# A change to a kernel

A Trainium2 kernel in raw Bass. Each change is traced through the code before it is run; then its result is given, and at the end why.

## The inputs

From the reference program:

~~~python
kernel_name = 'mk_xattn_ffn_d1_seqx_r8_817af8'
~~~

The reference program's inputs, by name, type and shape:

~~~text
x: float32 [8, 256, 128]
ctx_1024: float32 [8, 256, 128]
L0_xattn_Wi_w: float32 [8, 384]
L0_xattn_Wi_b: float32 [8]
L0_xattn_Wf_w: float32 [8, 384]
L0_xattn_Wf_b: float32 [8]
L0_xattn_gn_w: float32 [128]
L0_xattn_gn_b: float32 [128]
L0_ffn_router_w: float32 [128, 8]
L0_ffn_w1: float32 [8, 128, 128]
L0_ffn_w2: float32 [8, 128, 128]
L0_ffn_shared_gate_up: float32 [128, 256]
L0_ffn_shared_down: float32 [128, 128]
L0_ffn_shared_gate_w: float32 [128, 1]
~~~

## The kernel

This version passes the check below. Parts that the changes do not touch are left out, as marked.

~~~python
import numpy as np
from contextlib import ExitStack
import concourse.bass as bass
from concourse import mybir
B, S, D = 8, 256, 128
H, HD = 8, 16
E = 8
P = 128
C = 64
NT = B * S // P
TPB = S // P
NC = S // C
VW = HD + 1
HW = H * VW
BH = B * H
GRP = 4
NG = NT // GRP
HB = B // 2
HR = HB * H
EPS = 1e-5
NEG = -1e30
K_ID, K_BLK, K_TRI, K_IOTA, K_ONE, K_EPS, K_HALF = 0, 128, 136, 200, 208, 209, 210
K_MASK = K_HALF + 16
K_COLS = K_MASK + H * VW
def xattn_moe(nc, x_d, ctx_d, wi_d, wf_d, bi_d, bf_d, gnw_d, gnb_d, router_d, gate_d, w1_d, w2_d, gu_d,
              down_d, const_d, sel_d, m_scratch, out_d):
    f32, f16, u32 = mybir.dt.float32, mybir.dt.float16, mybir.dt.uint32
    ALU, ACT, AX = mybir.AluOpType, mybir.ActivationFunctionType, mybir.AxisListType
    ctx = ExitStack()
    with ctx:
        def sb(name, shape, dt=f32):
            return ctx.enter_context(nc.sbuf_tensor(name, shape, dt))
        def sem(name):
            return ctx.enter_context(nc.semaphore(name))
# ... lines 35 to 43 left out
        kT2 = sb("kT2", [P, 2, B * S], f16)
# ... lines 45 to 53 left out
        w1 = sb("w1", [P, E + 2, D])
        w12 = sb("w12", [P, 2, E + 2, D], f16)
# ... lines 56 to 76 left out
        T_G, T_EM, T_WQ, T_WK = 0, 2, 4, 6
# ... lines 78 to 95 left out
        x2 = sb("x2", [P, 2, TPB, D])
# ... lines 97 to 116 left out
        yT = sb("yT", [P, S])
        ob = sb("ob", [P, 2, TPB, D])
        ident = const[:, K_ID:K_ID + P]
        blk8 = const[:, K_BLK:K_BLK + H]
# ... lines 121 to 125 left out
        bank = [ctx.enter_context(nc.psum_tensor(f"bank{i}", [P, 512], f32)) for i in range(8)]
        pS = bank[0:2]
        pP, pC, pY = bank[2], bank[3], bank[4]
        pH = bank[5:7]
        pB = bank[7]
        pX = pS[1]
        consts_in, gatew_in, gn_in, ffn_in = sem("consts_in"), sem("gatew_in"), sem("gn_in"), sem("ffn_in")
        x_in = [sem(f"x_in{g}") for g in range(NG)]
        ctx_in = [sem(f"ctx_in{g}") for g in range(NG)]
        m_out, m_in, q_in, out_done = sem("m_out"), [sem("m_in0"), sem("m_in1")], \
            [sem("q_in0"), sem("q_in1")], [sem("out_done0"), sem("out_done1")]
        zeros_set, ones_set = sem("zeros_set"), sem("ones_set")
        var1_ready, rstd1_ready, q_ready = sem("var1_ready"), sem("rstd1_ready"), sem("q_ready")
        qT_done, kT_done, qT_hi, kT_hi, qT_lo, kT_lo = (sem(n) for n in (
            "qT_done", "kT_done", "qT_hi", "kT_hi", "qT_lo", "kT_lo"))
        qT_copied = sem("qT_copied")
        v_hi, v_lo = sem("v_hi"), sem("v_lo")
        wgT_done, wg_split = sem("wgT_done"), sem("wg_split")
        gates_done, gtok_ready, gateT_done = sem("gates_done"), sem("gtok_ready"), sem("gateT_done")
        abs_ready, ln_ready, act_chain = sem("abs_ready"), sem("ln_ready"), sem("act_chain")
        m_ready, negR_ready, md_ready, fac_ready = sem("m_ready"), sem("negR_ready"), sem("md_ready"), \
            sem("fac_ready")
        tokT_done, tok_ready = sem("tokT_done"), sem("tok_ready")
        w1_hi, w1_lo = sem("w1_hi"), sem("w1_lo")
        dve_chain, pool_chain = sem("dve_chain"), sem("pool_chain")
        expo0_ready = sem("expo0_ready")
        kw_ready, expo_ready, decay_ready, xg_ready = sem("kw_ready"), sem("expo_ready"), \
            sem("decay_ready"), sem("xg_ready")
        scores_done, ct_ready, ct_hi, ct_lo = sem("scores_done"), sem("ct_ready"), sem("ct_hi"), sem("ct_lo")
        state_done, cst_ready, intra_done, inter_done, y_ready = sem("state_done"), sem("cst_ready"), \
            sem("intra_done"), sem("inter_done"), sem("y_ready")
        vc_ready, back_copied, cT_hi = sem("vc_ready"), sem("back_copied"), sem("cT_hi")
        yw_ready, sq_ready, ve_ready, rstd_ready = sem("yw_ready"), sem("sq_ready"), sem("ve_ready"), \
            sem("rstd_ready")
        x2_ready, ve2_ready, rs2_ready, xn_ready = sem("x2_ready"), sem("ve2_ready"), sem("rs2_ready"), \
            sem("xn_ready")
        xnT_done, xnT_hi, xnT_lo = sem("xnT_done"), sem("xnT_hi"), sem("xnT_lo")
        logits_done, lg_ready, lm_ready, ex_ready, comb_ready = sem("logits_done"), sem("lg_ready"), \
            sem("lm_ready"), sem("ex_ready"), sem("comb_ready")
        combT_done, cT_ready = sem("combT_done"), sem("cT_ready")
        hid_done, cb_done, silu_ready, hc_ready, down_done = sem("hid_done"), sem("cb_done"), \
            sem("silu_ready"), sem("hc_ready"), sem("down_done")
        yT_ready, back_done, ob_ready = sem("yT_ready"), sem("back_done"), \
            sem("ob_ready")
        x_v = x_d.rearrange("b (t p) d -> p (b t) d", p=P)
        c_v = ctx_d.rearrange("b (t p) d -> p (b t) d", p=P)
        o_v = out_d.rearrange("b (t p) d -> p (b t) d", p=P)
        HSESS = E // 2 + 1
        block = ctx.enter_context(nc.Block())
        def store(sp, b):
            sp.wait_ge(ob_ready, b + 1)
            sp.dma_start(o_v[:, b * TPB:(b + 1) * TPB, :], ob[:, b % 2]).then_inc(out_done[b % 2], 16)
        def normalise(dve, g):
            dve.wait_ge(rstd1_ready, g + 1)
            for t in range(g * GRP, (g + 1) * GRP):
                ins = nc.vector.tensor_scalar(q[:, t], xs[:, t], mv1[:, t, 0:1], rs1[:, t:t + 1],
                                              ALU.subtract, ALU.mult)
            ins.then_inc(q_ready, 1)
        def m_copy(eng, hf):
            r = slice(hf * HR, (hf + 1) * HR)
            eng.wait_ge(m_ready, hf + 1)
            eng.dma_start(m_scratch[:, r, :].rearrange("n r i -> r n i"),
                          mm[r, :].rearrange("r (n i) -> r n i", n=NC)).then_inc(m_out, 16)
        def m_rows(eng, b):
            if b >= 2:
                eng.wait_ge(decay_ready, b - 1)
            for half in range(2):
                src = m_scratch[half::2, b * H:(b + 1) * H, :].rearrange("(o t) h i -> o t (h i)", o=1)\
                    .to_broadcast([C, TPB, H * C])
                eng.dma_start(mb[half * C:(half + 1) * C, b % 2].rearrange("p t h i -> p t (h i)"),
                              src).then_inc(m_in[b % 2], 16)
        def mask_tile(eng, b, t):
            return eng.tensor_tensor(
                dd[:, b % 2, t], tri.rearrange("p (o i) -> p o i", o=1).to_broadcast([P, H, C]),
                tok[:, T_G + t, b, :].rearrange("p (h o) -> p h o", o=1).to_broadcast([P, H, C]), ALU.add)
        def minus_m(eng, k, ts):
            ddf = dd[:, k, ts].rearrange("p t h i -> p (t h i)")
            return eng.tensor_tensor(ddf, ddf, mb[:, k, ts].rearrange("p t h i -> p (t h i)"), ALU.subtract)
        def ct_low(eng, k):
            return eng.tensor_tensor(
                ct2[:, k, 1].rearrange("p t h i -> p (t h i)"), ct[:, k].rearrange("p t h i -> p (t h i)"),
                ct2[:, k, 0].rearrange("p t h i -> p (t h i)"), ALU.subtract)
        QBANK = (bank[0], bank[1], bank[5], bank[5])
        CBANK = (bank[2], bank[3], bank[2], bank[6])
        @block.sync
        def _(sp):
            def tiles(g):
                a = g * GRP
                sp.dma_start(xs[:, a:a + GRP, :], x_v[:, a:a + GRP, :]).then_inc(x_in[g], 16)
                sp.dma_start(cx[:, a:a + GRP, :], c_v[:, a:a + GRP, :]).then_inc(ctx_in[g], 16)
            tiles(0)
            sp.dma_start(const[:, :], const_d).then_inc(consts_in, 16)
            tiles(1)
            sp.dma_start(wg[0:H, :], wi_d).then_inc(gatew_in, 16)
            sp.dma_start(wg[H:2 * H, :], wf_d).then_inc(gatew_in, 16)
            sp.dma_start(bi[:, :], bi_d).then_inc(gatew_in, 16)
            sp.dma_start(bf[:, :], bf_d).then_inc(gatew_in, 16)
            tiles(2)
            tiles(3)
            sp.dma_start(gnw[:, :], gnw_d).then_inc(gn_in, 16)
            sp.dma_start(gnb[:, :], gnb_d).then_inc(gn_in, 16)
            def q_planes(b):
                g = b * TPB // GRP
                sp.wait_ge(zeros_set, 2)
                sp.wait_ge(qT_hi, g + 1)
                sp.wait_ge(qT_lo, g + 1)
                if b >= 2:
                    sp.wait_ge(scores_done, TPB * (b - 1))
                for h in range(H):
                    r = slice(h * HD, (h + 1) * HD)
                    sp.dma_start(qblk[r, b % 2, :, h, :], qT2[r, :, b * S:(b + 1) * S])\
                        .then_inc(q_in[b % 2], 16)
            q_planes(0)
            q_planes(1)
            sp.dma_start(w1[:, 0:E, :], w1_d.rearrange("e d f -> d e f")).then_inc(ffn_in, 16)
            sp.dma_start(w1[:, E:E + 2, :], gu_d.rearrange("d (g f) -> d g f", g=2)).then_inc(ffn_in, 16)
            sp.dma_start(w2[:, 0:E, :], w2_d.rearrange("e f d -> f e d")).then_inc(ffn_in, 16)
            sp.dma_start(w2[:, E, :], down_d).then_inc(ffn_in, 16)
            sp.dma_start(wr[:, 0:E], router_d).then_inc(ffn_in, 16)
            sp.dma_start(wr[:, E:E + 1], gate_d).then_inc(ffn_in, 16)
            sp.dma_start(sel[:, :, :], sel_d).then_inc(ffn_in, 16)
            for b in range(B):
                if b == 1:
                    m_copy(sp, 1)
                if b + 2 < B:
                    if b + 2 == HB:
                        sp.wait_ge(m_out, 32)
                    m_rows(sp, b + 2)
                    q_planes(b + 2)
                if b >= 2:
                    store(sp, b - 2)
            for b in range(B - 2, B):
                store(sp, b)
            for k in range(2):
                sp.wait_ge(out_done[k], 16 * (B // 2))
        @block.gpsimd
        def _(pool):
            G = nc.gpsimd
# ... lines 264 to 269 left out
            G.memset(qblk[:, 1].rearrange("p a h s -> p (a h s)").bitcast(f32), 0.0).then_inc(zeros_set, 1)
            pool.wait_ge(consts_in, 16)
            def inverse_root(g):
                pool.wait_ge(var1_ready, g + 1)
                s = slice(g * GRP, (g + 1) * GRP)
                G.tensor_tensor(rs1[:, s], ve1[:, s], neghalf[:, 0:GRP], ALU.pow).then_inc(rstd1_ready, 1)
            def values_low(g):
                pool.wait_ge(v_hi, g + 1)
                a = slice(g * GRP, (g + 1) * GRP)
                G.tensor_tensor(v2[:, 1, a, :, 0:HD], vc[:, a].rearrange("p t (h d) -> p t h d", h=H),
                                v2[:, 0, a, :, 0:HD], ALU.subtract).then_inc(v_lo, 1)
            def masked_g(b):
                if b >= 2:
                    pool.wait_ge(ct_ready, TPB * (b - 1))
                if b == HB:
                    pool.wait_ge(tok_ready, 2)
                for t in range(TPB if b >= 1 else 1):
                    ins = mask_tile(G, b, t)
                ins.then_inc(pool_chain, 1)
            def exponent(b):
                k = b % 2
                pool.wait_ge(pool_chain, b + 1)
                pool.wait_ge(m_in[k], 32 * (b // 2 + 1))
                minus_m(G, k, slice(0, TPB if b >= 1 else 1)).then_inc(expo_ready, 1)
            def weighted_values(b):
                k = b % 2
                pool.wait_ge(vc_ready, b * TPB // GRP + 1)
                if b >= 2:
                    pool.wait_ge(state_done, b - 1)
                for v in range(4):
                    a = b * TPB + (1 if v == 3 else 0)
                    G.tensor_tensor(
                        kw[:, k, v, :, 0:HD], vc[:, a].rearrange("p (h d) -> p h d", h=H),
                        tok[:, T_WK + v, b, :].rearrange("p (h o) -> p h o", o=1).to_broadcast([P, H, HD]),
                        ALU.mult)
                G.tensor_copy(kw[:, k, :, :, HD], tok[:, T_WK:T_WK + 4, b, :]).then_inc(kw_ready, 1)
            def residual_bias(b):
                if b >= 2:
                    pool.wait_ge(x2_ready, b - 1)
                for t in range(TPB):
                    ins = G.tensor_tensor(xg[:, b % 2, t], xs[:, b * TPB + t], gnb[:, :], ALU.add)
                ins.then_inc(xg_ready, 1)
            def times_weight(b):
                pool.wait_ge(y_ready, b + 1)
                if b >= 1:
                    pool.wait_ge(x2_ready, b)
                G.tensor_tensor(yw[:, :, :].rearrange("p t (h d) -> p t h d", h=H), y[:, :, :, 0:HD],
                                gnw[:, :].rearrange("p (o h d) -> p o h d", o=1, h=H)
                                .to_broadcast([P, TPB, H, HD]), ALU.mult).then_inc(yw_ready, 1)
            def head_root(b):
                pool.wait_ge(ve_ready, b + 1)
                G.tensor_tensor(rstd[:, :], ve[:, :], neghalf, ALU.pow).then_inc(rstd_ready, 1)
            def token_root(b):
                pool.wait_ge(ve2_ready, b + 1)
                G.tensor_tensor(rs2[:, :], ve2[:, :], neghalf[:, 0:TPB], ALU.pow).then_inc(rs2_ready, 1)
            def finish(b):
                pool.wait_ge(back_copied, b + 1)
                G.tensor_tensor(ob[:, b % 2], ob[:, b % 2], x2[:, b % 2], ALU.add).then_inc(ob_ready, 1)
            inverse_root(0)
            inverse_root(1)
            inverse_root(2)
            pool.wait_ge(gn_in, 32)
            residual_bias(0)
            pool.wait_ge(tok_ready, 1)
            masked_g(0)
            weighted_values(0)
            exponent(0)
            inverse_root(3)
            masked_g(1)
            values_low(0)
            exponent(1)
            weighted_values(1)
            times_weight(0)
            head_root(0)
            residual_bias(1)
            pool.wait_ge(w1_hi, 1)
            G.tensor_tensor(w12[:, 1], w1[:, :, :], w12[:, 0], ALU.subtract).then_inc(w1_lo, 1)
            token_root(0)
            masked_g(2)
            exponent(2)
            values_low(1)
            weighted_values(2)
            for b in range(1, B):
                if b + 2 < B:
                    masked_g(b + 2)
                    exponent(b + 2)
                times_weight(b)
                if b + 1 < B:
                    residual_bias(b + 1)
                head_root(b)
                if b >= 2:
                    finish(b - 2)
                if b + 2 < B:
                    weighted_values(b + 2)
                token_root(b)
                if b % 2 == 0 and b // 2 + 1 < NG:
                    values_low(b // 2 + 1)
            for b in range(B - 2, B):
                finish(b)
        @block.scalar
        def _(act):
            A = nc.scalar
            A.preload_act_table_set("natural_log_exp_and_others")
            def values_high(g):
                act.wait_ge(vc_ready, g + 1)
                a = slice(g * GRP, (g + 1) * GRP)
                A.copy(v2[:, 0, a, :, 0:HD], vc[:, a].rearrange("p t (h d) -> p t h d", h=H)).then_inc(v_hi, 1)
            def ctx_high(g):
                s = slice(g * GRP * P, (g + 1) * GRP * P)
                act.wait_ge(kT_done, g + 1)
                A.copy(kT2[:, 0, s], CBANK[g][:, :]).then_inc(kT_hi, 1)
            def q_high(g):
                s = slice(g * GRP * P, (g + 1) * GRP * P)
                act.wait_ge(qT_done, g + 1)
                A.copy(qT2[:, 0, s], QBANK[g][:, :]).then_inc(qT_hi, 1)
            def q_copy(g):
                s = slice(g * GRP * P, (g + 1) * GRP * P)
                act.wait_ge(qT_lo, g + 1)
                A.copy(qT[:, s], QBANK[g][:, :]).then_inc(qT_copied, 1)
            def softplus(hf):
                r = slice(hf * HR, (hf + 1) * HR)
                act.wait_ge(gatew_in, 64)
                act.wait_ge(gateT_done, hf + 1)
                A.activation(absf[r, :], bank[6][r, S:2 * S], ACT.Abs, bias=bf[r, :]).then_inc(abs_ready, 1)
                act.wait_ge(abs_ready, hf + 1)
                A.activation(ef[r, :], absf[r, :], ACT.Exp, scale=-1.0).then_inc(act_chain, 1)
                act.wait_ge(act_chain, hf + 1)
                A.activation(lf[r, :], ef[r, :], ACT.Ln, bias=one[r, :]).then_inc(ln_ready, 1)
            def factors(hf):
                r = slice(hf * HR, (hf + 1) * HR)
                act.wait_ge(negR_ready, hf + 1)
                for n in range(NC - 1):
                    A.activation(wk[r, n, 0:(n + 1) * C], gg[r, 0:(n + 1) * C], ACT.Exp,
                                 bias=negR[r, n:n + 1])
                    A.activation(wq[r, (n + 1) * C:(n + 2) * C], mm[r, (n + 1) * C:(n + 2) * C],
                                 ACT.Exp, bias=mm[r, (n + 1) * C - 1:(n + 1) * C], scale=-1.0)
                act.wait_ge(md_ready, hf + 1)
                A.activation(em[r, :], md[r, :], ACT.Exp, scale=-1.0).then_inc(fac_ready, 1)
            def decay(b):
                act.wait_ge(expo_ready, b + 1)
                if b == 0:
                    act.wait_ge(expo0_ready, 1)
                f = dd[:, b % 2].rearrange("p t h i -> p (t h i)")
                A.activation(f, f, ACT.Exp).then_inc(decay_ready, 1)
            def ct_high(b):
                k = b % 2
                act.wait_ge(ct_ready, TPB * (b + 1))
                if b >= 2:
                    act.wait_ge(intra_done, TPB * (b - 1))
                A.copy(ct2[:, k, 0].rearrange("p t h i -> p (t h i)"),
                       ct[:, k].rearrange("p t h i -> p (t h i)")).then_inc(ct_hi, 1)
            def xn_high(b):
                act.wait_ge(xnT_done, b + 1)
                A.copy(xnT2[:, 0], pX[:, 0:S]).then_inc(xnT_hi, 1)
            def router_exp(b):
                act.wait_ge(lm_ready, b + 1)
                A.activation(ex[:, :, :], lm[:, :, :], ACT.Exp).then_inc(ex_ready, 1)
            def silu(b, s):
                n = HSESS * b + s
                act.wait_ge(hid_done, n + 1)
                if n >= 2:
                    act.wait_ge(hc_ready, n - 1)
                w = 2 * S if s < HSESS - 1 else S
                A.activation(hh[:, n % 2].rearrange("p e s -> p (e s)")[:, 0:w], pH[n % 2][:, 0:w],
                             ACT.Silu).then_inc(silu_ready, 1)
# ... lines 435 to 441 left out
            softplus(0)
            m_copy(act, 0)
            factors(0)
            act.wait_ge(m_out, 16)
            m_rows(act, 0)
            m_rows(act, 1)
            q_high(2)
            ctx_high(3)
            decay(0)
            act.wait_ge(ones_set, 6)
            values_high(0)
            q_copy(2)
            ct_high(0)
            decay(1)
            q_high(3)
            def cT_high(b):
                act.wait_ge(combT_done, b + 1)
                A.copy(cT2[0:E + 1, :], pX[0:E + 1, S:2 * S]).then_inc(cT_hi, 1)
            def experts_sum(b):
                act.wait_ge(down_done, HSESS * (b + 1))
                A.copy(yT[:, :], pY[:, 0:S]).then_inc(yT_ready, 1)
            def back_copy(b):
                act.wait_ge(back_done, b + 1)
                if b >= 2:
                    act.wait_ge(out_done[b % 2], 16 * (b // 2))
                A.copy(ob[:, b % 2].rearrange("p t d -> p (t d)"), pY[:, 0:S]).then_inc(back_copied, 1)
            def square(b):
                act.wait_ge(y_ready, b + 1)
                A.activation(sq[:, :, :], y[:, :, :, 0:HD].rearrange("p t h d -> p (t h) d"), ACT.Square)\
                    .then_inc(sq_ready, 1)
            square(0)
            ct_high(1)
            q_copy(3)
            act.wait_ge(ffn_in, 16 * 7)
            A.copy(w12[:, 0], w1[:, :, :]).then_inc(w1_hi, 1)
            values_high(1)
            softplus(1)
            factors(1)
            xn_high(0)
            decay(2)
            for b in range(1, B + 1):
                f = b - 1
                if f >= 1:
                    experts_sum(f - 1)
                if b < B:
                    square(b)
                router_exp(f)
                A.preload_act_table_set("silu_and_others")
                if f >= 1:
                    back_copy(f - 1)
                silu(f, 0)
                cT_high(f)
                silu(f, 1)
                if b + 1 < B:
                    ct_high(b + 1)
                silu(f, 2)
                if b % 2 == 0 and b // 2 + 1 < NG:
                    values_high(b // 2 + 1)
                silu(f, 3)
                silu(f, 4)
                if b < B:
                    A.preload_act_table_set("natural_log_exp_and_others")
                    xn_high(b)
                if b + 2 < B:
                    decay(b + 2)
            experts_sum(B - 1)
            back_copy(B - 1)
        @block.tensor
        def _(pe):
            PAIR = ((0, 0), (1, 0), (0, 1))
            pe.wait_ge(consts_in, 16)
            def turn_ctx(g):
                pe.wait_ge(ctx_in[g], 16)
                for t in range(GRP):
                    ins = pe.transpose(CBANK[g][:, t * P:(t + 1) * P], cx[:, g * GRP + t], ident)
                ins.then_inc(kT_done, 1)
            def turn_q(g):
                pe.wait_ge(q_ready, g + 1)
                for t in range(GRP):
                    ins = pe.transpose(QBANK[g][:, t * P:(t + 1) * P], q[:, g * GRP + t, :], ident)
                ins.then_inc(qT_done, 1)
            def gates(g):
                pe.wait_ge(qT_lo, g + 1)
                pe.wait_ge(kT_lo, g + 1)
                for t in range(g * GRP, (g + 1) * GRP):
                    o = bank[4][:, t * 16:(t + 1) * 16]
                    s = slice(t * P, (t + 1) * P)
                    for j, src in enumerate((qT2, kT2)):
                        for i, (u, v) in enumerate(PAIR):
                            ins = pe.matmul(o, src[:, u, s], wg2[:, v, j],
                                            start=(i + j == 0), stop=(i == 2 and j == 1))
                return ins
            def turn_gates(hf):
                n = hf + 1
                pe.wait_ge(gtok_ready, n)
                for i in range(2):
                    for t in range(TPB):
                        ins = pe.transpose(bank[6][0:n * HR, (i * TPB + t) * P:(i * TPB + t + 1) * P],
                                           gtok[:, i, t, 0:n * HB].rearrange("p b h -> p (b h)"), ident)
                ins.then_inc(gateT_done, 1)
            def turn_factors(hf):
                r = slice(hf * HR, (hf + 1) * HR)
                pe.wait_ge(fac_ready, hf + 1)
                pe.wait_ge(md_ready, hf + 1)
                if hf:
                    pe.wait_ge(tok_ready, hf)
                parts = [gg[r, 0:P], gg[r, P:S], em[r, 0:P], em[r, P:S], wq[r, 0:P], wq[r, P:S],
                         wk[r, 0, 0:P], wk[r, 1, 0:P], wk[r, 2, 0:P], wk[r, 2, P:S]]
                for i, part in enumerate(parts):
                    ins = pe.transpose(bank[7][:, i * HR:(i + 1) * HR], part, ident[r, r])
                ins.then_inc(tokT_done, 1)
            def scores(b, t):
                k = b % 2
                pe.wait_ge(q_in[k], 16 * H * (b // 2 + 1))
                if b == 0:
                    pe.wait_ge(qT_copied, t + 1)
                if b >= 1:
                    pe.wait_ge(ct_ready, TPB * (b - 1) + t + 1)
                for i, (u, v) in enumerate(PAIR):
                    for half in range(2):
                        n = 2 * t + half
                        a = b * S + n * C
                        ins = pe.matmul(pS[t][half * C:(half + 1) * C, :], kT2[:, u, a:a + C],
                                        qblk[:, k, v, :, n * C:(n + 1) * C],
                                        start=(i == 0), stop=(i == 2))
                ins.then_inc(scores_done, 1)
            def states(b):
                k = b % 2
                pe.wait_ge(kw_ready, b + 1)
                if b >= 1:
                    pe.wait_ge(y_ready, b)
                pe.matmul(pC[:, 0:3 * HW], cx[:, b * TPB], kw[:, k, 0:3].rearrange("p n h v -> p (n h v)"),
                          start=True, stop=False)
                pe.matmul(pC[:, 2 * HW:3 * HW], cx[:, b * TPB + 1], kw[:, k, 3].rearrange("p h v -> p (h v)"),
                          start=False, stop=True).then_inc(state_done, 1)
            def intra(b, t, hs):
                k = b % 2
                if t == 0 and hs[0] == 0:
                    pe.wait_ge(ct_lo, b + 1)
                    pe.wait_ge(v_lo, b * TPB // GRP + 1)
                    if b >= 1:
                        pe.wait_ge(y_ready, b)
                for h in hs:
                    for i, (u, v) in enumerate(PAIR):
                        for half in range(2):
                            r = slice(half * C, (half + 1) * C)
                            ins = pe.matmul(pP[r, t * HW + h * VW:t * HW + (h + 1) * VW],
                                            ct2[r, k, u, t, h, :], v2[r, v, b * TPB + t, h, :],
                                            start=(i == 0), stop=(i == 2))
                if hs[-1] == H - 1:
                    ins.then_inc(intra_done, 1)
            LOW, HIGH = range(H // 2), range(H // 2, H)
            def inter(b):
                k = b % 2
                pe.wait_ge(cst_ready, b + 1)
                for n in range(1, NC):
                    t, half = n // 2, n % 2
                    a = b * S + n * C
                    ins = pe.matmul(pC[half * C:(half + 1) * C, t * HW:(t + 1) * HW], qT[:, a:a + C],
                                    cst[:, k, n - 1].rearrange("p h v -> p (h v)"), start=True, stop=True)
                ins.then_inc(inter_done, 1)
            def xn_turn(b):
                pe.wait_ge(xn_ready, b + 1)
                pe.wait_ge(ct_ready, TPB * min(b + 2, B))
                for t in range(TPB):
                    ins = pe.transpose(pX[:, t * P:(t + 1) * P], xn[:, t], ident)
                ins.then_inc(xnT_done, 1)
            def logits(b):
                pe.wait_ge(xnT_lo, b + 1)
                for t in range(TPB):
                    s = slice(t * P, (t + 1) * P)
                    for i, (u, v) in enumerate(PAIR):
                        ins = pe.matmul(pX[:, S + t * (E + 1):S + (t + 1) * (E + 1)], xnT2[:, u, s], wr2[:, v],
                                        start=(i == 0), stop=(i == 2))
                ins.then_inc(logits_done, 1)
            def comb_turn(b):
                pe.wait_ge(comb_ready, b + 1)
                for t in range(TPB):
                    ins = pe.transpose(pX[0:E + 1, S + t * P:S + (t + 1) * P], comb[:, t], ident)
                ins.then_inc(combT_done, 1)
            def hidden(b, s):
                n = HSESS * b + s
                if n >= 2:
                    pe.wait_ge(silu_ready, n - 1)
                    if (n - 2) % HSESS == HSESS - 1:
                        pe.wait_ge(hc_ready, n - 1)
                for j in range(2):
                    for i, (u, v) in enumerate(PAIR):
                        ins = pe.matmul(pH[n % 2][:, j * S:(j + 1) * S], w12[:, u, 2 * s + j], xnT2[:, v],
                                        start=(i == 0), stop=(i == 2))
                ins.then_inc(hid_done, 1)
            def weights(b, s):
                n = HSESS * b + s
                if s == 0:
                    pe.wait_ge(cT_ready, b + 1)
                if n >= 1:
                    pe.wait_ge(hc_ready, n)
                for j in range(2 if s < HSESS - 1 else 1):
                    ins = pe.matmul(pB[:, j * S:(j + 1) * S], sel[:, 2 * s + j], cT2[:, :],
                                    start=True, stop=True)
                ins.then_inc(cb_done, 1)
            def down(b, s):
                n = HSESS * b + s
                pe.wait_ge(hc_ready, n + 1)
                if s == 0 and b >= 1:
                    pe.wait_ge(back_copied, b)
                for j in range(2 if s < HSESS - 1 else 1):
                    e = 2 * s + j
                    ins = pe.matmul(pY[:, 0:S], w2[:, e], hc[:, n % 2, j], start=(e == 0), stop=(e == E))
                ins.then_inc(down_done, 1)
            def back(b):
                pe.wait_ge(yT_ready, b + 1)
                for t in range(TPB):
                    ins = pe.transpose(pY[:, t * P:(t + 1) * P], yT[:, t * P:(t + 1) * P], ident)
                ins.then_inc(back_done, 1)
            turn_ctx(0)
            turn_q(0)
            turn_ctx(1)
            pe.wait_ge(gatew_in, 64)
            for i in range(3):
                ins = pe.transpose(bank[5][:, i * 16:(i + 1) * 16], wg[:, i * D:(i + 1) * D],
                                   ident[0:2 * H, 0:2 * H])
            ins.then_inc(wgT_done, 1)
            turn_q(1)
            pe.wait_ge(kT_lo, 1)
            turn_ctx(2)
            pe.wait_ge(wg_split, 1)
            gates(0)
            gates(1).then_inc(gates_done, 1)
            turn_gates(0)
            scores(0, 0)
            scores(0, 1)
            turn_factors(0)
            turn_q(2)
            turn_ctx(3)
            states(0)
            scores(1, 0)
            scores(1, 1)
            inter(0)
            intra(0, 0, range(H))
            intra(0, 1, range(H))
            pe.wait_ge(qT_copied, 3)
            turn_q(3)
            states(1)
            gates(2)
            gates(3).then_inc(gates_done, 1)
            turn_gates(1)
            inter(1)
            intra(1, 0, range(H))
            xn_turn(0)
            intra(1, 1, range(H))
            turn_factors(1)
            logits(0)
            pe.wait_ge(w1_lo, 1)
            pe.wait_ge(qT_copied, NG)
            for b in range(1, B + 1):
                f = b - 1
                ahead = b + 1 < B
                hidden(f, 0)
                hidden(f, 1)
                if f >= 1:
                    back(f - 1)
                if ahead:
                    scores(b + 1, 0)
                comb_turn(f)
                if ahead:
                    states(b + 1)
                hidden(f, 2)
                if b == 1:
                    pe.wait_ge(tok_ready, 2)
                weights(f, 0)
                if ahead:
                    scores(b + 1, 1)
                weights(f, 1)
                down(f, 0)
                hidden(f, 3)
                weights(f, 2)
                down(f, 1)
                if ahead:
                    inter(b + 1)
                weights(f, 3)
                down(f, 2)
                if ahead:
                    intra(b + 1, 0, LOW)
                hidden(f, 4)
                if b < B:
                    xn_turn(b)
                if ahead:
                    intra(b + 1, 0, HIGH)
                weights(f, 4)
                down(f, 3)
                if ahead:
                    intra(b + 1, 1, LOW)
                down(f, 4)
                if ahead:
                    intra(b + 1, 1, HIGH)
                if b < B:
# ... lines 739 to 741 left out
        def _(dve):
            V = nc.vector
            chain = [0]
            def step(ins):
                chain[0] += 1
                ins.then_inc(dve_chain, 1)
                return chain[0]
            def settle(n=None):
                dve.wait_ge(dve_chain, chain[0] if n is None else n)
            def link(ins):
                step(ins)
                settle()
            def over(ap, n):
                m = ap.shape[1]
                return ap.rearrange("p (m o) -> p m o", o=1).to_broadcast([ap.shape[0], m, n])
            def stats(g):
                dve.wait_ge(x_in[g], 16)
                for t in range(g * GRP, (g + 1) * GRP):
                    ins = step(V.bn_stats(st1[:, t], xs[:, t]))
                return ins
            def moments(g, n):
                settle(n)
                for t in range(g * GRP, (g + 1) * GRP):
                    step(V.bn_aggr(mv1[:, t], st1[:, t]))
                settle()
                s = slice(g * GRP, (g + 1) * GRP)
                V.tensor_scalar(ve1[:, s], mv1[:, s, 1], EPS, None, ALU.add).then_inc(var1_ready, 1)
            def ctx_low(g):
                s = slice(g * GRP * P, (g + 1) * GRP * P)
                dve.wait_ge(kT_hi, g + 1)
                V.tensor_tensor(kT2[:, 1, s], CBANK[g][:, :], kT2[:, 0, s], ALU.subtract).then_inc(kT_lo, 1)
            def q_low(g):
                s = slice(g * GRP * P, (g + 1) * GRP * P)
                dve.wait_ge(qT_hi, g + 1)
                V.tensor_tensor(qT2[:, 1, s], QBANK[g][:, :], qT2[:, 0, s], ALU.subtract)\
                    .then_inc(qT_lo, 1)
            def gate_tokens(hf):
                dve.wait_ge(gates_done, hf + 1)
                src = bank[4][:, 0:2 * H * NT].rearrange("p (b t g h) -> p b t g h", b=B, t=TPB, g=2)
                bs = slice(hf * HB, (hf + 1) * HB)
                for i in range(2):
                    for t in range(TPB):
                        ins = V.tensor_copy(gtok[:, i, t, bs], src[:, bs, t, i, :])
                ins.then_inc(gtok_ready, 1)
            def gate_rows(hf):
                r = slice(hf * HR, (hf + 1) * HR)
                gi, gf = bank[6][r, 0:S], bank[6][r, S:2 * S]
                dve.wait_ge(abs_ready, hf + 1)
                dve.wait_ge(gatew_in, 64)
                link(V.tensor_scalar(mf[r, :], gf, bf[r, :], 0.0, ALU.add, ALU.min))
                dve.wait_ge(ln_ready, hf + 1)
                link(V.tensor_tensor_scan(csum[r, :], mf[r, :], lf[r, :], 0.0, ALU.add, ALU.subtract))
                link(V.scalar_tensor_tensor(gg[r, :], gi, bi[r, :], csum[r, :], ALU.add, ALU.subtract))
                V.tensor_tensor_scan(mm[r, :], gg[r, :], gg[r, :], -3e38, ALU.max, ALU.max)\
                    .then_inc(m_ready, 1)
                dve.wait_ge(m_ready, hf + 1)
                V.tensor_scalar(negR[r, :], mm[r, C - 1::C], -1.0, None, ALU.mult).then_inc(negR_ready, 1)
                V.tensor_tensor(md[r, :], csum[r, :], mm[r, :], ALU.add).then_inc(md_ready, 1)
            def token_factors(hf):
                dve.wait_ge(tokT_done, hf + 1)
                V.tensor_copy(tok[:, :, hf * HB:(hf + 1) * HB].rearrange("p i b h -> p i (b h)"),
                              bank[7][:, 0:10 * HR].rearrange("p (i r) -> p i r", i=10)).then_inc(tok_ready, 1)
                dve.wait_ge(tok_ready, hf + 1)
            def centre(g):
                dve.wait_ge(ctx_in[g], 16)
                hs, a = slice(g * GRP * H, (g + 1) * GRP * H), slice(g * GRP, (g + 1) * GRP)
                x = cx[:, a].rearrange("p t (h d) -> p (t h) d", h=H)
                link(V.tensor_reduce(vsum[:, hs], x, AX.X, ALU.add))
                V.scalar_tensor_tensor(vc[:, a].rearrange("p t (h d) -> p (t h) d", h=H), over(vsum[:, hs], HD),
                                       -1.0 / HD, x, ALU.mult, ALU.add).then_inc(vc_ready, 1)
            V.memset(qblk[:, 0].rearrange("p a h s -> p (a h s)").bitcast(f32), 0.0).then_inc(zeros_set, 1)
            moments(0, stats(0))
# ... lines 814 to 822 left out
            link(V.tensor_copy(wg2[:, 0], wgs[:, :, :]))
            V.tensor_tensor(wg2[:, 1], wgs[:, :, :], wg2[:, 0], ALU.subtract).then_inc(wg_split, 1)
            ctx_low(1)
            q_low(1)
# ... lines 827 to 841 left out
            def scores_decay(b, t):
                k = b % 2
                dve.wait_ge(decay_ready, b + 1)
                dve.wait_ge(scores_done, TPB * b + t + 1)
                V.scalar_tensor_tensor(ct[:, k, t].rearrange("p h i -> p (h i)"), pS[t][:, :],
                                       HD ** -0.5, dd[:, k, t].rearrange("p h i -> p (h i)"),
                                       ALU.mult, ALU.mult).then_inc(ct_ready, 1)
            def states(b):
                dve.wait_ge(state_done, b + 1)
                if b >= 2:
                    dve.wait_ge(inter_done, b - 1)
                V.tensor_tensor(cst[:, b % 2].rearrange("p n h v -> p n (h v)"),
                                pC[:, 0:3 * HW].rearrange("p (n m) -> p n m", n=3),
                                mask.rearrange("p (o m) -> p o m", o=1).to_broadcast([P, 3, HW]),
                                ALU.mult).then_inc(cst_ready, 1)
            def sums(b):
# ... lines 858 to 863 left out
                V.tensor_tensor(y[:, :].rearrange("p t h v -> p (t h v)"), pP[:, 0:2 * HW],
                                ti[:, :].rearrange("p t h v -> p (t h v)"), ALU.add).then_inc(y_ready, 1)
            def variance(b):
                dve.wait_ge(sq_ready, b + 1)
                link(V.tensor_reduce(vs[:, :], sq[:, :, :], AX.X, ALU.add))
                V.scalar_tensor_tensor(ve[:, :], vs[:, :], 1.0 / HD, den2[:, :, :].rearrange("p t h -> p (t h)"),
                                       ALU.mult, ALU.add).then_inc(ve_ready, 1)
            def group_norm(b):
                k = b % 2
                dve.wait_ge(rstd_ready, b + 1)
                dve.wait_ge(yw_ready, b + 1)
                dve.wait_ge(xg_ready, b + 1)
                if b >= 2:
                    dve.wait_ge(ob_ready, b - 1)
                link(V.tensor_tensor(yn[:, :, :].rearrange("p t (h d) -> p (t h) d", h=H),
                                     yw[:, :, :].rearrange("p t (h d) -> p (t h) d", h=H),
                                     over(rstd[:, :], HD), ALU.mult))
                V.tensor_tensor(x2[:, k], yn[:, :, :], xg[:, k], ALU.add).then_inc(x2_ready, 1)
                dve.wait_ge(x2_ready, b + 1)
                for t in range(TPB):
                    step(V.bn_stats(st2[:, t], x2[:, k, t]))
                settle()
                for t in range(TPB):
                    step(V.bn_aggr(mv2[:, t], st2[:, t]))
                settle()
                V.tensor_scalar(ve2[:, :], mv2[:, :, 1], EPS, None, ALU.add).then_inc(ve2_ready, 1)
            def layer_norm(b):
                dve.wait_ge(rs2_ready, b + 1)
                if b >= 1:
                    dve.wait_ge(xnT_done, b)
                for t in range(TPB):
                    ins = V.tensor_scalar(xn[:, t], x2[:, b % 2, t], mv2[:, t, 0:1], rs2[:, t:t + 1],
                                          ALU.subtract, ALU.mult)
                ins.then_inc(xn_ready, 1)
            def xn_low(b):
                dve.wait_ge(xnT_hi, b + 1)
                V.tensor_tensor(xnT2[:, 1], pX[:, 0:S], xnT2[:, 0], ALU.subtract).then_inc(xnT_lo, 1)
            def den_low(b):
                dve.wait_ge(y_ready, b + 1)
                return step(V.scalar_tensor_tensor(den[:, :, :], y[:, :, :, HD], -1.0,
                                                   tok[:, T_EM:T_EM + TPB, b, :], ALU.mult, ALU.max))
            def den_high(n):
                settle(n)
                return step(V.tensor_tensor(den[:, :, :], y[:, :, :, HD], den[:, :, :], ALU.max))
            def den_guard(n):
                settle(n)
                return step(V.tensor_scalar(den[:, :, :], den[:, :, :], 1e-6, None, ALU.add))
            def den_square(n):
                settle(n)
                return step(V.scalar_tensor_tensor(den2[:, :, :], den[:, :, :], EPS, den[:, :, :],
                                                   ALU.mult, ALU.mult))
# ... lines 915 to 951 left out
            def cT_low(b):
                dve.wait_ge(cT_hi, b + 1)
                V.tensor_tensor(cT2[32:32 + E + 1, :], pX[0:E + 1, S:2 * S], cT2[0:E + 1, :], ALU.subtract)\
                    .then_inc(cT_ready, 1)
            def weigh(b, s):
                n = HSESS * b + s
                dve.wait_ge(silu_ready, n + 1)
                dve.wait_ge(cb_done, n + 1)
                if n >= 2:
                    dve.wait_ge(down_done, n - 1)
                if s < HSESS - 1:
                    V.tensor_tensor(hc[:, n % 2].rearrange("p e s -> p (e s)"), pB[:, :],
                                    hh[:, n % 2].rearrange("p e s -> p (e s)"), ALU.mult)\
                        .then_inc(hc_ready, 1)
                else:
                    link(V.tensor_tensor(up[:, :], pH[n % 2][:, S:2 * S], hh[:, n % 2, 0], ALU.mult))
                    V.tensor_tensor(hc[:, n % 2, 0], pB[:, 0:S], up[:, :], ALU.mult).then_inc(hc_ready, 1)
            def low_half(b):
                dve.wait_ge(ct_hi, b + 1)
                if b >= 2:
                    dve.wait_ge(intra_done, TPB * (b - 1))
                ct_low(V, b % 2).then_inc(ct_lo, 1)
# ... lines 974 to 976 left out
            states(0)
            normalise(dve, 3)
            ctx_low(3)
            centre(1)
            sums(0)
            den_square(den_guard(den_high(den_low(0))))
            variance(0)
            for t in range(TPB):
                scores_decay(1, t)
            q_low(3)
            states(1)
            low_half(1)
            gate_tokens(1)
            group_norm(0)
            gate_rows(1)
            layer_norm(0)
            dve.wait_ge(ffn_in, 16 * 7)
            link(V.tensor_copy(wr2[:, 0], wr[:, :]))
            link(V.tensor_tensor(wr2[:, 1], wr[:, :], wr2[:, 0], ALU.subtract))
            xn_low(0)
            for b in range(1, B + 1):
                f = b - 1
                ahead = b + 1 < B
                if b < B:
                    sums(b)
                route(f, b)
                if b < B:
                    variance(b)
                cT_low(f)
                if b == 1:
                    token_factors(1)
                if ahead:
                    scores_decay(b + 1, 0)
                weigh(f, 0)
                if ahead:
                    scores_decay(b + 1, 1)
                    states(b + 1)
                weigh(f, 1)
                if b < B:
                    group_norm(b)
                weigh(f, 2)
                if ahead:
                    low_half(b + 1)
                if b < B:
                    layer_norm(b)
                weigh(f, 3)
                if b % 2 == 1 and b // 2 + 2 < NG:
                    centre(b // 2 + 2)
                if b < B:
                    xn_low(b)
                weigh(f, 4)
def constants():
    c = np.zeros((P, K_COLS), np.float32)
    p = np.arange(P)
    c[:, K_ID:K_ID + P] = np.eye(P)
    c[p, K_BLK + p // HD] = 1
    c[:, K_TRI:K_TRI + C] = np.where(np.arange(C)[None, :] < (p % C)[:, None], NEG, 0)
    c[:, K_IOTA:K_IOTA + E] = np.arange(E)
    c[:, K_ONE] = 1
    c[:, K_EPS] = EPS
    c[:, K_HALF:K_HALF + 16] = -0.5
    for h in range(H):
        c[h * HD:(h + 1) * HD, K_MASK + h * VW:K_MASK + (h + 1) * VW] = HD ** -0.5
    sel = np.zeros((64, E + 1, P), np.float16)
    for e in range(E + 1):
        sel[e, e] = 1
        sel[32 + e, e] = 1
    return c, sel
def kernel(**inputs):
# ... lines 1046 to 1052 left out
    named = [("x", a["x"]), ("ctx", a["ctx_1024"]), ("wi", a["L0_xattn_Wi_w"]), ("wf", a["L0_xattn_Wf_w"]),
             ("bi", _np.tile(a["L0_xattn_Wi_b"], B).reshape(BH, 1)),
             ("bf", _np.tile(a["L0_xattn_Wf_b"], B).reshape(BH, 1)),
             ("gnw", _np.tile(a["L0_xattn_gn_w"], (P, 1))), ("gnb", _np.tile(a["L0_xattn_gn_b"], (P, 1))),
             ("router", a["L0_ffn_router_w"]), ("gate", a["L0_ffn_shared_gate_w"]), ("w1", a["L0_ffn_w1"]),
             ("w2", a["L0_ffn_w2"]), ("gu", a["L0_ffn_shared_gate_up"]), ("down", a["L0_ffn_shared_down"]),
             ("const", const), ("sel", sel)]
    arrays, args = {}, []
    for name, v in named:
        arrays[f"in_{name}"] = v
        args.append(nc.dram_tensor(f"in_{name}", v.shape, _mybir.dt.from_np(v.dtype),
                                   kind="ExternalInput").ap())
    args.append(nc.dram_tensor("m_scratch", (NC, BH, C), _mybir.dt.float32, kind="Internal").ap())
    args.append(nc.dram_tensor("out_0", (B, S, D), _mybir.dt.float32, kind="ExternalOutput").ap())
# ... lines 1067 to 1070 left out
~~~

## The check

Each version is built for the chip and then run in the instruction-level simulator with its race detector on. The run must end, and the outputs must be finite and agree with the reference within bounds. A version can fail by a data race, a semaphore race, a deadlock, NaN or inf, wrong values, a read of memory that it has not written, or a refusal by the build. The simulator fills memory that was never written with NaN and refuses most reads of bytes that still belong to an earlier tile.

## Change 1, to the kernel above

~~~diff
--- before.py
+++ after.py
@@ -146,7 +146,7 @@
         m_ready, negR_ready, md_ready, fac_ready = sem("m_ready"), sem("negR_ready"), sem("md_ready"), \
             sem("fac_ready")
         tokT_done, tok_ready = sem("tokT_done"), sem("tok_ready")
-        w1_hi, w1_lo = sem("w1_hi"), sem("w1_lo")
+        w1_in, w1_hi, w1_lo = sem("w1_in"), sem("w1_hi"), sem("w1_lo")
         dve_chain, pool_chain = sem("dve_chain"), sem("pool_chain")
         expo0_ready = sem("expo0_ready")
         kw_ready, expo_ready, decay_ready, xg_ready = sem("kw_ready"), sem("expo_ready"), \
@@ -237,8 +237,8 @@
                         .then_inc(q_in[b % 2], 16)
             q_planes(0)
             q_planes(1)
-            sp.dma_start(w1[:, 0:E, :], w1_d.rearrange("e d f -> d e f")).then_inc(ffn_in, 16)
-            sp.dma_start(w1[:, E:E + 2, :], gu_d.rearrange("d (g f) -> d g f", g=2)).then_inc(ffn_in, 16)
+            sp.dma_start(w1[:, 0:E, :], w1_d.rearrange("e d f -> d e f")).then_inc(w1_in, 16)
+            sp.dma_start(w1[:, E:E + 2, :], gu_d.rearrange("d (g f) -> d g f", g=2)).then_inc(w1_in, 16)
             sp.dma_start(w2[:, 0:E, :], w2_d.rearrange("e f d -> f e d")).then_inc(ffn_in, 16)
             sp.dma_start(w2[:, E, :], down_d).then_inc(ffn_in, 16)
             sp.dma_start(wr[:, 0:E], router_d).then_inc(ffn_in, 16)
@@ -339,11 +339,11 @@
             values_low(0)
             exponent(1)
             weighted_values(1)
+            pool.wait_ge(w1_hi, 1)
+            G.tensor_tensor(w12[:, 1], w1[:, :, :], w12[:, 0], ALU.subtract).then_inc(w1_lo, 1)
             times_weight(0)
             head_root(0)
             residual_bias(1)
-            pool.wait_ge(w1_hi, 1)
-            G.tensor_tensor(w12[:, 1], w1[:, :, :], w12[:, 0], ALU.subtract).then_inc(w1_lo, 1)
             token_root(0)
             masked_g(2)
             exponent(2)
@@ -364,8 +364,7 @@
                 token_root(b)
                 if b % 2 == 0 and b // 2 + 1 < NG:
                     values_low(b // 2 + 1)
-            for b in range(B - 2, B):
-                finish(b)
+            finish(B - 2)
         @block.scalar
         def _(act):
             A = nc.scalar
@@ -452,6 +451,8 @@
             values_high(0)
             q_copy(2)
             ct_high(0)
+            act.wait_ge(w1_in, 32)
+            A.copy(w12[:, 0], w1[:, :, :]).then_inc(w1_hi, 1)
             decay(1)
             q_high(3)
             def cT_high(b):
@@ -472,11 +473,8 @@
             square(0)
             ct_high(1)
             q_copy(3)
-            act.wait_ge(ffn_in, 16 * 7)
-            A.copy(w12[:, 0], w1[:, :, :]).then_inc(w1_hi, 1)
             values_high(1)
             softplus(1)
-            factors(1)
             xn_high(0)
             decay(2)
             for b in range(1, B + 1):
@@ -502,10 +500,11 @@
                 if b < B:
                     A.preload_act_table_set("natural_log_exp_and_others")
                     xn_high(b)
+                if b == 1:
+                    factors(1)
                 if b + 2 < B:
                     decay(b + 2)
             experts_sum(B - 1)
-            back_copy(B - 1)
         @block.tensor
         def _(pe):
             PAIR = ((0, 0), (1, 0), (0, 1))
@@ -531,6 +530,9 @@
                             ins = pe.matmul(o, src[:, u, s], wg2[:, v, j],
                                             start=(i + j == 0), stop=(i == 2 and j == 1))
                 return ins
+            def keep_busy(n):
+                for i in range(n):
+                    pe.matmul(bank[2][:, :], kT2[:, 0, 0:P], kT2[:, 0, 0:512], start=True, stop=True)
             def turn_gates(hf):
                 n = hf + 1
                 pe.wait_ge(gtok_ready, n)
@@ -544,7 +546,7 @@
                 pe.wait_ge(fac_ready, hf + 1)
                 pe.wait_ge(md_ready, hf + 1)
                 if hf:
-                    pe.wait_ge(tok_ready, hf)
+                    pe.wait_ge(hc_ready, HSESS)
                 parts = [gg[r, 0:P], gg[r, P:S], em[r, 0:P], em[r, P:S], wq[r, 0:P], wq[r, P:S],
                          wk[r, 0, 0:P], wk[r, 1, 0:P], wk[r, 2, 0:P], wk[r, 2, P:S]]
                 for i, part in enumerate(parts):
@@ -674,6 +676,7 @@
             turn_factors(0)
             turn_q(2)
             turn_ctx(3)
+            keep_busy(12)
             states(0)
             scores(1, 0)
             scores(1, 1)
@@ -690,7 +693,6 @@
             intra(1, 0, range(H))
             xn_turn(0)
             intra(1, 1, range(H))
-            turn_factors(1)
             logits(0)
             pe.wait_ge(w1_lo, 1)
             pe.wait_ge(qT_copied, NG)
@@ -698,7 +700,11 @@
                 f = b - 1
                 ahead = b + 1 < B
                 hidden(f, 0)
+                if b == 1:
+                    pe.wait_ge(md_ready, 2)
                 hidden(f, 1)
+                if b == 2:
+                    turn_factors(1)
                 if f >= 1:
                     back(f - 1)
                 if ahead:
@@ -707,7 +713,7 @@
                 if ahead:
                     states(b + 1)
                 hidden(f, 2)
-                if b == 1:
+                if b == 2:
                     pe.wait_ge(tok_ready, 2)
                 weights(f, 0)
                 if ahead:
@@ -717,13 +723,13 @@
                 hidden(f, 3)
                 weights(f, 2)
                 down(f, 1)
+                hidden(f, 4)
                 if ahead:
                     inter(b + 1)
                 weights(f, 3)
                 down(f, 2)
                 if ahead:
                     intra(b + 1, 0, LOW)
-                hidden(f, 4)
                 if b < B:
                     xn_turn(b)
                 if ahead:
@@ -986,11 +992,11 @@
             q_low(3)
             states(1)
             low_half(1)
+            group_norm(0)
             gate_tokens(1)
-            group_norm(0)
+            layer_norm(0)
             gate_rows(1)
-            layer_norm(0)
-            dve.wait_ge(ffn_in, 16 * 7)
+            dve.wait_ge(ffn_in, 16 * 5)
             link(V.tensor_copy(wr2[:, 0], wr[:, :]))
             link(V.tensor_tensor(wr2[:, 1], wr[:, :], wr2[:, 0], ALU.subtract))
             xn_low(0)
@@ -1003,7 +1009,7 @@
                 if b < B:
                     variance(b)
                 cT_low(f)
-                if b == 1:
+                if b == 2:
                     token_factors(1)
                 if ahead:
                     scores_decay(b + 1, 0)
@@ -1025,6 +1031,11 @@
                 if b < B:
                     xn_low(b)
                 weigh(f, 4)
+            k = (B - 1) % 2
+            dve.wait_ge(back_done, B)
+            dve.wait_ge(out_done[k], 16 * ((B - 1) // 2))
+            V.tensor_tensor(ob[:, k], pY[:, 0:S].rearrange("p (t d) -> p t d", t=TPB), x2[:, k], ALU.add)\
+                .then_inc(ob_ready, 1)
 def constants():
     c = np.zeros((P, K_COLS), np.float32)
     p = np.arange(P)
~~~

### Trace

1. Hunks, in order.
- New semaphore `w1_in`.
- The two `w1` loads increment `w1_in`; `ffn_in` keeps five loads.
- Pool: the `w12[:, 1]` subtraction moves ahead of `times_weight(0)`; the tail loses `finish(B - 1)`.
- ACT: the `w12[:, 0]` copy moves after `ct_high(0)`; `factors(1)` moves to the end of trip b=1; `back_copy(B - 1)` is removed.
- PE: `keep_busy` writes bank 2; `turn_factors(1)` moves to trip b=2 and waits `hc_ready` 5; `md_ready` 2 is awaited before `hidden(0, 1)`; the `tok_ready` 2 wait moves to b=2; `hidden(f, 4)` moves earlier.
- DVE: `group_norm(0)`, `layer_norm(0)` and the gate work are reordered; the `ffn_in` wait becomes 80; `token_factors(1)` moves to b=2; a final add writes `ob[:, 1]` and increments `ob_ready`.

2. Load counts. `w1_in` gets two increments of 16, and ACT waits 32, so both loads have landed. `ffn_in` now counts `w2` twice, `wr` twice and `sel`, giving 80, which DVE awaits. PE reads `sel` after `cT_ready` and `w2` after `hc_ready`, both incremented by DVE after that wait. Closed on the printed lines.

3. Does the earlier `w12` work make a cycle? ACT reaches it after `ct_high(0)` and waits only for DMA. The sync queue issues those loads after `q_planes(1)`, which uses group 0 for b=1. Pool waits `w1_hi` after `exponent(1)`, so ACT's next `decay(1)`, needing `expo_ready` 2, is fed. PE's `pe.wait_ge(w1_lo, 1)` still guards the first hidden matmul. No cycle.

4. `keep_busy(12)` writes all of bank 2 from `kT2[:, 0, 0:512]`. The source was written by `ctx_high(0)`, and `gates(1)` waited `kT_lo` 2, so the read is ordered. Bank 2 is also `CBANK[2]`, read by `ctx_high(2)` and `ctx_low(2)`. Is `ctx_low(2)` finished? PE has waited `md_ready` 1, `fac_ready` 1 and `q_ready` 3; no printed PE wait asks `kT_lo` 3 here. The positions of `ctx_high(2)` and `ctx_low(2)` are in left-out lines. If `ctx_low(2)` stands ahead of `gate_rows(0)` or `normalise(dve, 2)`, the strict DVE queue and those waits cover it. This remains undecided. The later `intra(0, ...)` writes bank 2 from the same engine with `start=True` on its first products, so the scratch values are replaced.

5. DVE reorder in the prologue. `group_norm(0)` needs `yw_ready`, `rstd_ready` and `xg_ready` from Pool, which need `y_ready` 1 and `sq_ready` 1. ACT reaches `square(0)` after `q_high(3)`, fed by `turn_q(3)`, which precedes the PE wait on `gtok_ready` 2. `layer_norm(0)` needs `token_root(0)`, also independent of the gates. `turn_gates(1)` and `xn_turn(0)` then follow. No cycle.

6. Bank 6 after `turn_factors(1)` moved: `hidden(0, 1)` has n=1 and writes `pH[1]`, bank 6, which holds gates read by `softplus(1)` and `gate_rows(1)`. The new `pe.wait_ge(md_ready, 2)` comes after the DVE reads, and those waited `abs_ready` 2, after ACT's read. Closed.

7. Second-half factors. ACT trip b=1 runs `xn_high(1)`, then `factors(1)`, after the exponential table is reloaded. PE at b=2 runs `hidden(1, 0)`, `hidden(1, 1)`, then `turn_factors(1)`, writing bank 7. `hc_ready` 5 means `weigh(0, 0)` to `weigh(0, 4)` have read `pB`. DVE at b=2 copies after `cT_low(1)`; PE issues `comb_turn(1)` before waiting `tok_ready` 2, so no PE–DVE cycle appears. Pool's `masked_g(4)` waits `tok_ready` 2 at b=2, before its users; first use of batch 4 factors follows. `weights(1, 0)` overwrites bank 7 only after the `tok_ready` wait. What `route` awaits is left out.

8. `hidden(f, 4)` uses the bank of s=2. With n=5f+4 it waits `silu_ready` n-1=5f+3, which is `silu(f, 2)`. ACT reaches that after `ct_high(b + 1)`, whose scores PE issued earlier. It also still precedes `xn_turn(b)`, so `xnT2` is still the old batch. Closed.

9. Final add, data side. k=1. `back_done` 8 puts the last transposes in bank 4 before the DVE read; `back_copy(7)` is gone. `x2[:, 1]` was completed under `dve.wait_ge(x2_ready, b + 1)` at b=7. `out_done[1]` 48 covers stores 1, 3 and 5, so `ob[:, 1]` is free. One PSUM input and one SBUF input with an SBUF output are legal on VectorE.

10. Final add, semaphore side. `ob_ready` formerly came from Pool alone. Now Pool supplies increments for `finish(0)` to `finish(6)`, seven, and DVE an eighth. `store(sp, 6)` waits `sp.wait_ge(ob_ready, 7)`. Is Pool's seventh ordered before DVE's?
- DVE's chain: `back_done` 8 comes from `back(7)`, which waits `yT_ready` 8, from `experts_sum(7)`. ACT issues that after `back_copy(6)`. That orders `back_copied` 7, which only permits `finish(6)` to begin.
- `out_done[1]` 48 covers `store(5)`, which needs `ob_ready` 6.
- DVE's last `ob_ready` wait is in `group_norm(7)`, value 6, covering `finish(5)`.
- No printed DVE wait covers `finish(6)`, the last Pool instruction.
With six Pool increments, DVE's may arrive seventh and release `store(6)` while `finish(6)` is still adding into `ob[:, 0]`. The engines are unsynchronized apart from semaphores, as the Trainium skill's big-picture page states. So the wait for 7 can be met by two different unordered increments. `store(7)` waits the full 8 and is sound.

11. Weighing. The printed lines establish the `ob_ready` fault regardless of the usual timing, in which Pool probably wins. The bank 2 question comes earlier in the run but depends on unseen lines. The moved factors and the `w1` split close. The forecast is a semaphore race on `ob_ready`, at the wait in `store(sp, 6)`.

Verdict before the run: it fails with a semaphore race (chance of passing: 13 in 100).

### Result

The version failed with a semaphore race.

~~~text
SemaphoreRace: DVE (I-3578) increments semaphore 194:ob_ready from 7 to 8 and is not ordered after SP (I-202)'s wait for it >= 7, which can be met by Pool (I-427) (incremented it to 7) and also by this update: on hardware the wait may pass after either.
~~~

## Trying a fix

Step 10 found it: Pool's I-427, from `finish(6)`, makes 7, DVE's I-3578 makes 8, and SP's I-202 waits for 7 in `store(sp, 6)`. DVE must observe the seventh Pool increment before its final add; a wait there keeps the add on DVE.

~~~diff
--- before.py
+++ after.py
@@ -1033,4 +1033,5 @@
                 weigh(f, 4)
             k = (B - 1) % 2
+            dve.wait_ge(ob_ready, B - 1)
             dve.wait_ge(back_done, B)
             dve.wait_ge(out_done[k], 16 * ((B - 1) // 2))
~~~

Pool alone supplies the seven increments that the new wait counts, so DVE's eighth is ordered after them and cannot release `store(sp, 6)`. `finish(6)` needs `back_copied` 7 and nothing from this tail, so no cycle arises. `store(sp, 7)` still waits for 8. The race stood at the last DVE instruction, so little remains hidden; the output comparison is a residual risk. Chance of passing: 93 in 100.

The patched version passed the check.

The run confirms that the race report is gone and the outputs agree; the patched version was not run on a chip. The patch cures the fault and gives up the overlap of DVE's last add with `finish(6)`. "DVE must observe the seventh Pool increment before its final add" is too strong: an order after SP's wait, such as `out_done[0]` at 64, or a separate semaphore for the last add awaited by `store(7)`, would also do.

## Why change 1 failed

The deciding rule is the race detector's: an increment that a wait does not count is safe when it is ordered after the wait or after the increments counted, and races when it is ordered after neither and can stand in for an increment counted. Before change 1, `finish` on Pool was the only producer. A chip can be harmed: the Trainium skill's big-picture page says engines synchronize only through semaphores, so `store(6)` could send out `ob[:, 0]` before `x2` is added.

The trace in hindsight. The forecast before the first run was right, and step 10 decided it. Step 4 left the order of `ctx_low(2)` before `keep_busy` undecided because those lines are left out, and step 7 left open what `route` awaits. The patched version keeps both pieces of code and passed, so the check found no fault there; that settles nothing about a chip.

To carry over. When one of several increments of a counting semaphore moves to another engine, check for every earlier wait value that the new producer's increment is ordered after that wait or after the increments that the wait counts; otherwise it can stand in for the increment meant.
